# A change to a kernel

A Trainium2 kernel in raw Bass. Each change is traced through the code before it is run; then its result is given, and at the end why.

## The inputs

From the reference program:

~~~python
kernel_name = 'mk_xattn_seq_d2_seqx_r8_2ecdf2'
~~~

The reference program's inputs, by name, type and shape:

~~~text
x: float32 [64, 128, 128]
ctx_1024: float32 [64, 77, 128]
mask_Bx1xSxS2_ff0: float32 [64, 1, 128, 77]
mask_1x1xSxS2_ff0: float32 [1, 1, 128, 77]
mask_1xSxS2_bk1: bool [1, 128, 77]
L0_xattn_ln1_w: float32 [128]
L0_xattn_ln2_w: float32 [128]
L0_xattn_Wq: float32 [128, 1024]
L0_xattn_Wk: float32 [128, 256]
L0_xattn_Wv: float32 [128, 256]
L0_xattn_Wo: float32 [1024, 128]
L0_xattn_Wgate: float32 [128, 512]
L0_xattn_Wup: float32 [128, 512]
L0_xattn_Wdown: float32 [512, 128]
L1_xattn_position_encoding: float32 [1, 512, 128]
L1_xattn_content_bias: float32 [16, 64]
L1_xattn_position_bias: float32 [16, 64]
L1_xattn_segment_encoding: float32 [2, 16, 64]
L1_xattn_segment_bias: float32 [16, 64]
L1_xattn_Wq: float32 [128, 16, 64]
L1_xattn_Wk: float32 [128, 16, 64]
L1_xattn_Wv: float32 [128, 16, 64]
L1_xattn_Wr: float32 [128, 16, 64]
L1_xattn_Wo: float32 [128, 16, 64]
L1_xattn_ln1_gamma: float32 [128]
L1_xattn_ln1_beta: float32 [128]
L1_xattn_W1: float32 [128, 512]
L1_xattn_b1: float32 [512]
L1_xattn_W2: float32 [512, 128]
L1_xattn_b2: float32 [128]
L1_xattn_ln2_gamma: float32 [128]
L1_xattn_ln2_beta: float32 [128]
~~~

## The kernel

This version passes the check below. Parts that the changes do not touch are left out, as marked.

~~~python
from contextlib import ExitStack
import concourse.bass as bass
from concourse import mybir
F32 = mybir.dt.float32
F32R = mybir.dt.float32r
U8 = mybir.dt.uint8
ALU = mybir.AluOpType
ACT = mybir.ActivationFunctionType
AX = mybir.AxisListType
B, S, C, H = 64, 128, 77, 128
NH, D = 16, 64
CC = NH // 2
GKV = 4
FF = 512
FC = FF // 128
J = S + C - 1
CW1 = C + 1
BANKS = [(0, 6), (6, 11), (11, 16)]
Z_HEADS = [(0, 3), (3, 6), (6, 9), (9, 12), (12, 15), (15, 16)]
BANK = 512
S_BANKS = (6, 7, 0, 1)
SCALE = 1.0 / 8.0
EPS0, EPS1 = 1e-6, 1e-12
LATER_SHAPES = {"wr1": [128, NH * D], "pos": [128, J], "small": [128, 5, CC], "wqT": [128, CC, H], "wkT": [128, CC, H],
                "ctxT": [128, B, C], "wv1": [128, NH * D], "w1": [128, FF], "b1": [128, FC], "seg": [128, C],
                "cmask": [128, C], "wo1": [128, CC, H], "w2": [128, FC, H], "rows": [128, 5, H]}
LATER = len(LATER_SHAPES)
def at_least(eng, sem, value):
    if isinstance(value, int) and value <= 0:
        return
    eng.wait_ge(sem, value)
def upto_last(count):
    return min(count, B) if isinstance(count, int) else count
def dma_after(sp, sem, value):
    if isinstance(value, int):
        at_least(sp, sem, value)
    else:
        sp.wait_ge(sem, value)
        sp.nop(nofuse=True)
def by_pairs(eng, first, end, step):
    with eng.Fori(first // 2, end // 2) as half:
        for k in range(2):
            step(2 * half + (first % 2 + k), (first + k) % 2)
def active(b):
    return not isinstance(b, int) or 0 <= b < B
def steady_and_last(eng, step):
    for t in range(3):
        step(t, t % 2)
    by_pairs(eng, 3, B - 3, step)
    for t in range(B - 3, B + 2):
        step(t, t % 2)
def product_of_parts(nc, out, stationary, moving):
    (sh, sl), (mh, ml) = stationary, moving
# ... lines 54 to 59 stand in the diff
    return ap.unsqueeze(2).to_broadcast([ap.shape[0], ap.shape[1], n])
def layer0(nc, d, x1T, ident, ps, halfneg, load_later):
    with ExitStack() as ctx:
        def sb(name, shape, dt=F32):
            return ctx.enter_context(nc.sbuf_tensor("l0_" + name, shape, dt))
        def sem(name):
            return ctx.enter_context(nc.semaphore("l0_" + name))
        wq = sb("wq", [128, NH * D])
        wkv = sb("wkv", [128, 2 * GKV * D])
        wo = sb("wo", [128, CC, H])
        wgu = sb("wgu", [128, 2 * FF])
        wd = sb("wd", [128, FC, H])
        lns = sb("lns", [128, 2])
        rope_q = sb("rope_q", [128, 2 * D])
        rope_k = sb("rope_k", [C, 2 * D])
        XC = [sb(f"XC{p}", [128, 2, H]) for p in range(2)]
        XT = [sb(f"XT{p}", [128, S]) for p in range(2)]
        CT = [sb(f"CT{p}", [128, C]) for p in range(2)]
        XS = [[sb(f"XS{p}{n}", [128, S], F32R) for n in "hl"] for p in range(2)]
        CS = [[sb(f"CS{p}{n}", [128, C], F32R) for n in "hl"] for p in range(2)]
        wqs = [sb(f"wq{n}", [128, NH * D], F32R) for n in "hl"]
        wkvs = [sb(f"wkv{n}", [128, 2 * GKV * D], F32R) for n in "hl"]
        MK = [sb(f"MK{p}", [128, C]) for p in range(2)]
        XR = [sb(f"XR{p}", [128, H]) for p in range(2)]
        sq = sb("sq", [128, 2, H])
        ss = sb("ss", [128, 2])
        ms = sb("ms", [128, 2])
        rstd = [sb(f"rstd{p}", [128, 2]) for p in range(2)]
        KS = sb("KS", [C, GKV * D])
        KA = sb("KA", [C, GKV * D])
        KB = sb("KB", [C, GKV * D])
        VA = [sb(f"VA{p}", [C, GKV, D]) for p in range(2)]
        QE = sb("QE", [128, NH * D])
        QA = sb("QA", [128, NH, D])
        QB = sb("QB", [128, NH, D])
        QT = sb("QT", [128, CC, S])
        KT = sb("KT", [128, 2, 2, C])
        P = sb("P", [128, NH, C])
        MX = sb("MX", [128, NH])
        PT = sb("PT", [C, NH, S])
        RS = sb("RS", [128, NH])
        AT = sb("AT", [128, CC, S])
        XP = [sb(f"XP{p}", [128, H]) for p in range(2)]
        sq2 = sb("sq2", [128, H])
        ss2 = sb("ss2", [128, 1])
        ms2 = sb("ms2", [128, 1])
        rs2 = sb("rs2", [128, 1])
        HN = sb("HN", [128, H])
        HNT = sb("HNT", [128, S])
        TH = sb("TH", [128, FF])
        SG = sb("SG", [128, FF])
        HT = sb("HT", [128, FC, S])
        w_first, w_rest = sem("w_first"), sem("w_rest")
        x_in = [sem(f"x_in{p}") for p in range(2)]
        mk_in = [sem(f"mk_in{p}") for p in range(2)]
        xr_in = [sem(f"xr_in{p}") for p in range(2)]
        w_scaled, w_high, w_split = sem("w_scaled"), sem("w_high"), sem("w_split")
        x_high, x_split = sem("x_high"), sem("x_split")
        pads = sem("pads")
        squared, summed, mean_ready, rstd_ready = (sem(n) for n in ("squared", "summed", "mean_ready", "rstd_ready"))
        q_ready, q_out, kv_ready, kv_out = (sem(n) for n in ("q_ready", "q_out", "kv_ready", "kv_out"))
        q_sin, q_cos, q_roped, k_parts, k_roped = (sem(n) for n in ("q_sin", "q_cos", "q_roped", "k_parts", "k_roped"))
        qt_ready, kt_ready, qt_out, kt_out = sem("qt_ready"), sem("kt_ready"), sem("qt_out"), sem("kt_out")
        s_ready, s_masked, s_max, s_centred, p_ready = (sem(n) for n in ("s_ready", "s_masked", "s_max", "s_centred", "p_ready"))
        pt_ready, pt_out = sem("pt_ready"), sem("pt_out")
        sum_ready, sum_inv, p_normed = sem("sum_ready"), sem("sum_inv"), sem("p_normed")
        pv_ready, at_out, wo_ready, xp_ready = sem("pv_ready"), sem("at_out"), sem("wo_ready"), sem("xp_ready")
        sq2_ready, mean2_ready, rstd2_ready, hn_ready = (sem(n) for n in ("sq2_ready", "mean2_ready", "rstd2_ready", "hn_ready"))
        hnt_ready, hnt_out, gate_ready, up_ready = (sem(n) for n in ("hnt_ready", "hnt_out", "gate_ready", "up_ready"))
        tanh_ready, silu_ready, ht_ready = sem("tanh_ready"), sem("silu_ready"), sem("ht_ready")
        down_ready, x1t_out = sem("down_ready"), sem("x1t_out")
        block = ctx.enter_context(nc.Block())
        @block.sync
        def _(sp):
            def load(b, p):
                dma_after(sp, squared, b - 1)
                dma_after(sp, x_split, b - 1)
                sp.dma_start(XC[p][:, 0, :], d["x"][b, :, :]).then_inc(x_in[p], 16)
                sp.dma_start(XC[p][0:C, 1, :], d["ctx"][b, :, :]).then_inc(x_in[p], 16)
                sp.dma_start(XT[p][:, :], d["xT"][b, :, :]).then_inc(x_in[p], 16)
# ... lines 140 to 165 left out
            by_pairs(sp, 4, B, both)
            load_residual(B - 1, 1)
        @block.tensor
        def _(pe):
# ... lines 170 to 206 left out
            def scores(f, k):
                if k == 0:
                    pe.wait_ge(kt_out, f + 1)
                    at_least(pe, at_out, 2 * f)
                pe.wait_ge(qt_out, 2 * f + k + 1)
                for c in range(4 * k, 4 * k + 4):
                    mm = nc.tensor.matmul(ps[:, S_BANKS[c // 2], (c % 2) * 2 * C:(c % 2 + 1) * 2 * C], QT[:, c, :],
                                          KT[:, k, :, :].rearrange("p u c -> p (u c)"), start=True, stop=True)
                mm.then_inc(s_ready, 1)
# ... lines 216 to 241 left out
            def step(t, p):
                if active(t):
                    transpose_probs(t)
                    weigh_values(t, p, 0)
                    weigh_values(t, p, 1)
                if active(t + 1):
                    transpose_k(t + 1)
                if active(t - 2):
                    down(t - 2, p)
                if active(t + 1):
                    transpose_q(t + 1, 0)
                    transpose_q(t + 1, 1)
                if active(t + 1):
                    scores(t + 1, 0)
                if active(t - 1):
                    transpose_normed(t - 1)
                if active(t + 1):
                    scores(t + 1, 1)
                if active(t - 1):
                    gate(t - 1)
                    up(t - 1)
                if active(t + 2):
                    project_kv(t + 2, p)
                    project(t + 2, p)
                if active(t):
                    project_out(t)
# ... lines 268 to 273 left out
            steady_and_last(pe, step)
        @block.scalar
        def _(act):
            def split_high(f, p):
# ... lines 278 to 280 left out
                nc.scalar.copy(XS[p][0][:, :], XT[p][:, :])
                nc.scalar.copy(CS[p][0][:, :], CT[p][:, :]).then_inc(x_high, 1)
            def probs_evict(m):
                at_least(act, pv_ready, 2 * m)
                for g, bank in enumerate((6, 7, 0, 1)):
                    act.wait_ge(pt_ready, 4 * m + g + 1)
                    nc.scalar.copy(PT[:, 4 * g:4 * g + 4, :], ps[0:C, bank, :].rearrange("c (n q) -> c n q", n=4)).then_inc(pt_out, 1)
            def attn_evict(m):
                at_least(act, wo_ready, m)
                for k in range(2):
                    act.wait_ge(pv_ready, 2 * m + k + 1)
                    nc.scalar.copy(AT[:, 4 * k:4 * k + 4, :], ps[:, 6 + k, :].rearrange("c (n q) -> c n q", n=4)).then_inc(at_out, 1)
            def k_evict(f):
                at_least(act, s_ready, 2 * f)
                act.wait_ge(kt_ready, f + 1)
                for u in range(2):
                    h = slice(64 * u, 64 * u + 64)
                    last = nc.scalar.copy(KT[h, :, u, :], ps[h, 2, 0:2 * C].rearrange("p (a c) -> p a c", a=2))
                last.then_inc(kt_out, 1)
            def qt_evict(f, k):
                act.wait_ge(qt_ready, 2 * f + k + 1)
                nc.scalar.copy(QT[:, 4 * k:4 * k + 4, :], ps[:, k, :].rearrange("c (n q) -> c n q", n=4)).then_inc(qt_out, 1)
            def x1_evict(e):
                act.wait_ge(down_ready, e + 1)
                nc.scalar.copy(x1T[:, e, :], ps[:, 3, 0:S]).then_inc(x1t_out, 1)
# ... lines 306 to 309 left out
            def normed_evict(e):
                act.wait_ge(hnt_ready, e + 1)
                at_least(act, up_ready, e)
                nc.scalar.copy(HNT[:, :], ps[:, 5, 0:S]).then_inc(hnt_out, 1)
# ... lines 314 to 334 left out
            def step(t, p):
                if active(t):
                    probs_evict(t)
                    attn_evict(t)
                if active(t + 1):
                    k_evict(t + 1)
                if active(t - 2):
                    x1_evict(t - 2)
                if active(t + 1):
                    qt_evict(t + 1, 0)
                    qt_evict(t + 1, 1)
                if active(t - 1):
                    normed(t - 1, 1 - p)
                    normed_evict(t - 1)
                    tanh(t - 1)
                if active(t + 1):
                    exps(t + 1, 0)
                if active(t + 2):
                    kv_evict(t + 2, p)
                if active(t + 1):
                    exps(t + 1, 1)
                if active(t + 2):
                    q_evict(t + 2, p, 0)
                    q_evict(t + 2, p, 1)
                if active(t + 3):
                    split_high(t + 3, 1 - p)
# ... lines 361 to 363 left out
            nc.scalar.copy(wqs[0][:, :], wq[:, :])
            nc.scalar.copy(wkvs[0][:, :], wkv[:, :]).then_inc(w_high, 1)
# ... lines 366 to 368 left out
            steady_and_last(act, step)
        @block.vector
        def _(dve):
            def mask_max(f, p):
# ... lines 373 to 375 left out
                for k in range(2):
                    dve.wait_ge(s_ready, 2 * f + k + 1)
# ... lines 378 to 432 left out
            def step(t, p):
                if active(t + 1):
                    mask_max(t + 1, 1 - p)
                    normalise(t + 1)
                if active(t - 1):
                    silu(t - 1)
                if active(t + 2):
                    rope(t + 2)
                if active(t):
                    residual(t, p)
                if active(t + 3):
                    mean_squares(t + 3, 1 - p)
# ... lines 445 to 461 left out
            steady_and_last(dve, step)
        @block.gpsimd
        def _(pool):
# ... lines 465 to 492 left out
            def split_low(f, p):
                pool.wait_ge(x_high, f + 1)
                nc.gpsimd.tensor_tensor(XS[p][1][:, :], XT[p][:, :], XS[p][0][:, :], ALU.subtract)
# ... lines 496 to 500 left out
            def step(t, p):
                if active(t + 1):
                    centre(t + 1)
                if active(t + 2):
                    rope_keys(t + 2)
                    rope_cos(t + 2)
                if active(t):
                    rstd_mlp(t)
                if active(t + 3):
                    rstd_x(t + 3, 1 - p)
                    split_low(t + 3, 1 - p)
# ... lines 512 to 516 left out
            steady_and_last(pool, step)
# ... lines 518 to 520 left out
        def sb(name, shape, dt=F32):
            return ctx.enter_context(nc.sbuf_tensor("pr_" + name, shape, dt))
# ... lines 523 to 624 left out
            last.then_inc(pb_ready, 1)
            for u, h in halves:
                nc.gpsimd.tensor_copy(WB[h, :, u, 0:H], wqT[h, :, :])
                last = nc.gpsimd.tensor_copy(WB[h, :, u, H], cb[h, :])
            last.then_inc(wb_ready, 1)
def position_terms(nc, t, bd, x1T, ps):
    GM, WT, U = t["GM"], t["WT"], t["U"]
    with ExitStack() as ctx:
        def sb(name, shape, dt=F32):
            return ctx.enter_context(nc.sbuf_tensor("pt_" + name, shape, dt))
        def sem(name):
            return ctx.enter_context(nc.semaphore("pt_" + name))
        xq = [sb(f"xq{p}", [128, 2, B]) for p in range(2)]
        ev = [sb(f"ev{j}", [128, NH, CW1]) for j in range(4)]
        xq_ready, g_ready, w_added, u_added, u_added_v = (sem(n) for n in ("xq_ready", "g_ready", "w_added", "u_added", "u_added_v"))
        stored = [sem(f"stored{j}") for j in range(4)]
        POOL_HEADS = BANKS[1][1]
        block = ctx.enter_context(nc.Block())
        def loop(eng, step):
            for j in range(4):
                step(j, j)
            with eng.Fori(1, S // 8) as four:
                for j in range(4):
                    step(4 * four + j, j)
        @block.scalar
        def _(act):
            def step(k, j):
                at_least(act, g_ready, 3 * (k - 1))
                nc.scalar.copy(xq[j % 2][:, :, :], x1T[:, :, bass.ds(2 * k, 2)].rearrange("p b s -> p s b")).then_inc(xq_ready, 1)
            loop(act, step)
        @block.tensor
        def _(pe):
            def step(k, j):
                pe.wait_ge(xq_ready, k + 1)
                at_least(pe, w_added, 3 * (k - 1))
                for g, (a, z) in enumerate(BANKS):
                    nc.tensor.matmul(ps[:, 3 * (j % 2) + g, 0:(z - a) * CW1], xq[j % 2][:, :, :].rearrange("p s b -> p (s b)"),
                                     GM[:, a:z, bass.ds(S - 2 - 2 * k, CW1)], start=True, stop=True).then_inc(g_ready, 1)
            loop(pe, step)
        @block.vector
        def _(dve):
            def step(k, j):
                at_least(dve, stored[j], 8 * (k - j))
                for g, (a, z) in enumerate(BANKS):
                    dve.wait_ge(g_ready, 3 * k + g + 1)
                    nc.vector.tensor_tensor(ev[j][:, a:z, :], ps[:, 3 * (j % 2) + g, 0:(z - a) * CW1].rearrange("p (n c) -> p n c", c=CW1),
                                            WT[:, a:z, bass.ds(S - 2 - 2 * k, CW1)], ALU.add).then_inc(w_added, 1)
                dve.wait_ge(w_added, 3 * k + 3)
                nc.vector.tensor_tensor(ev[j][:, POOL_HEADS:, :], ev[j][:, POOL_HEADS:, :], U[:, POOL_HEADS:, :], ALU.add) \
                    .then_inc(u_added_v, 1)
            loop(dve, step)
        @block.gpsimd
        def _(pool):
            def step(k, j):
                pool.wait_ge(w_added, 3 * k + 2)
                nc.gpsimd.tensor_tensor(ev[j][:, 0:POOL_HEADS, :], ev[j][:, 0:POOL_HEADS, :], U[:, 0:POOL_HEADS, :], ALU.add) \
                    .then_inc(u_added, 1)
            loop(pool, step)
        @block.sync
        def _(sp):
            def step(k, j):
                dma_after(sp, u_added, k + 1)
                dma_after(sp, u_added_v, k + 1)
                for s in range(2):
                    sp.dma_start(bd[:, 2 * k + s, :], ev[j][64 * s:64 * s + 64, :, :].rearrange("b n c -> b (n c)")).then_inc(stored[j], 16)
            loop(sp, step)
            for j in range(4):
                sp.wait_ge(stored[j], 32 * (S // 8))
def layer1(nc, d, t, bd, out, x1T, ident, ps, halfneg):
    MT, DW, DC, ctxT = t["MT"], t["DW"], t["DC"], t["ctxT"]
    with ExitStack() as ctx:
        def sb(name, shape, dt=F32):
            return ctx.enter_context(nc.sbuf_tensor("l1_" + name, shape, dt))
        def sem(name):
            return ctx.enter_context(nc.semaphore("l1_" + name))
        wv, wo, w1, w2, b1, rows, seg8, nm, w_in = (t[n] for n in ("wv1", "wo1", "w1", "w2", "b1", "rows", "seg", "cmask", "later_in"))
        seg = sb("seg", [128, C])
        XT = [sb(f"XT{p}", [128, S]) for p in range(2)]
        CS = [[sb(f"CS{p}{n}", [128, C], F32R) for n in "hl"] for p in range(2)]
        wvs = [sb(f"wv{n}", [128, NH * D], F32R) for n in "hl"]
# ... lines 705 to 711 stand in the diff
        MX = sb("MX", [128, NH])
        PT = sb("PT", [C, NH, S])
        RS = sb("RS", [128, NH])
        AT = sb("AT", [128, CC, S])
        Y = sb("Y", [128, 2, H])
        st = sb("st", [128, 2, 6])
        mv = sb("mv", [128, 2, 2])
        ve = sb("ve", [128, 2])
        rs = sb("rs", [128, 2])
        NRM = sb("NRM", [128, 2, H])
        Z1 = sb("Z1", [128, H])
        ZB = [sb(f"ZB{p}", [128, H]) for p in range(2)]
        ZT = sb("ZT", [128, S])
        HT = sb("HT", [128, FC, S])
        OUT = [sb(f"OUT{p}", [128, H]) for p in range(2)]
        bd_in = [sem(f"bd_in{p}") for p in range(2)]
        stored = [sem(f"stored{p}") for p in range(2)]
        names = ("w_high w_split c_split seg_ready xt_ready dd_ready ds_ready t_seg bd_masked t_ready z_ready z_out v_ready v_out s_ready s_added s_max "
                 "s_centred p_ready pt_ready pt_out sum_ready sum_inv p_normed pv_ready at_out wo_ready "
                 "y_ready stat1 var1 rstd1 nrm1 z1_ready zb_ready zt_ready zt_out h_ready ht_out down_ready "
                 "w_ready stat2 var2 rstd2 nrm2 out_ready").split()
        e = {n: sem(n) for n in names}
        block = ctx.enter_context(nc.Block())
        @block.sync
        def _(sp):
            def load(b, p):
                dma_after(sp, e["t_ready"], b - 1)
                v = bd[b, :, :].rearrange("(k s) e -> s k e", s=2)
                for s in range(2):
                    w = NH * CW1 - 1
                    sp.dma_start(BD[p][s:128:2, :, :].rearrange("q n c -> q (n c)")[:, 0:w], v[s, :, 1 - s:1 - s + w]).then_inc(bd_in[p], 16)
            load(0, 0)
            load(1, 1)
            def store(b, p):
                dma_after(sp, e["out_ready"], b + 1)
                sp.dma_start(out[b, :, :], OUT[p][:, :]).then_inc(stored[p], 16)
            def step(b, p):
                load(b, p)
                store(b - 5, 1 - p)
            for b in range(2, 5):
                load(b, b % 2)
            step(5, 1)
            by_pairs(sp, 6, B, step)
            for b in range(B - 5, B):
                store(b, b % 2)
            for p in range(2):
                sp.wait_ge(stored[p], 16 * (B // 2))
        @block.tensor
        def _(pe):
            def rows_and_segments(f, p):
                at_least(pe, e["zt_out"], f - 1)
                at_least(pe, e["ds_ready"], f + 1)
                if active(f):
                    mm = nc.tensor.transpose(ps[:, 3, 128:256], XT[p][:, :], ident[:, :])
                if active(f + 1):
                    pe.wait_ge(e["xt_ready"], f + 2)
# ... lines 768 to 791 stand in the diff
                pe.wait_ge(e["c_split"], f + 1)
                for k in range(2):
                    product_of_parts(nc, ps[0:C, 4 + k, :], [a[:, :] for a in CS[p]], [w[:, k * 512:(k + 1) * 512] for w in wvs]) \
                        .then_inc(e["v_ready"], 1)
            def transpose_probs(m):
                pe.wait_ge(e["ds_ready"], m + 2)
                for g, bank in enumerate((3, 4, 5, 3)):
                    pe.wait_ge(e["p_normed"], 3 * m + min(g + 1, 3))
                    if g == 1:
                        pe.wait_ge(e["v_out"], 2 * (m + 1))
                    if g == 3:
                        pe.wait_ge(e["pt_out"], 4 * m + 1)
                    for n in range(4 * g, 4 * g + 4):
                        mm = nc.tensor.transpose(ps[0:C, bank, (n % 4) * S:(n % 4 + 1) * S], P[:, n, :], ident[:, :])
                    mm.then_inc(e["pt_ready"], 1)
            def weigh_values(m, p, k):
                pe.wait_ge(e["pt_out"], 4 * m + 2 + 2 * k)
                for c in range(4 * k, 4 * k + 4):
                    for u in range(2):
                        mm = nc.tensor.matmul(ps[64 * u:64 * u + 64, 4 + k, (c % 4) * S:(c % 4 + 1) * S], VA[p][:, 2 * c + u, :],
                                              PT[:, 2 * c + u, :], start=True, stop=True)
                mm.then_inc(e["pv_ready"], 1)
            def project_out(m):
                pe.wait_ge(e["at_out"], 2 * (m + 1))
                at_least(pe, e["w_ready"], m - 1)
                for c in range(CC):
                    mm = nc.tensor.matmul(ps[:, 7, 0:H], AT[:, c, :], wo[:, c, :], start=(c == 0), stop=(c == CC - 1))
                mm.then_inc(e["wo_ready"], 1)
            def transpose_normed(b):
                pe.wait_ge(e["z1_ready"], b + 1)
                nc.tensor.transpose(ps[:, 3, 0:S], Z1[:, :], ident[:, :]).then_inc(e["zt_ready"], 1)
            def up(b):
                pe.wait_ge(e["zt_out"], b + 1)
                at_least(pe, e["ht_out"], b)
                for k in range(FC):
                    mm = nc.tensor.matmul(ps[:, 6, k * S:(k + 1) * S], w1[:, k * 128:(k + 1) * 128], ZT[:, :], start=True, stop=True)
                mm.then_inc(e["h_ready"], 1)
            def down(b):
                pe.wait_ge(e["ht_out"], b + 1)
                pe.wait_ge(e["y_ready"], upto_last(b + 2))
                at_least(pe, e["w_ready"], b)
# ... lines 833 to 850 stand in the diff
                    down(t - 2)
                if active(t - 1):
                    up(t - 1)
                if active(t + 1):
# ... lines 855 to 867 stand in the diff
                if not isinstance(f, int) or f >= 2:
                    act.wait_ge(e["dd_ready"], f)
# ... lines 870 to 882 stand in the diff
                for g, bank in enumerate((3, 4, 5, 3)):
                    act.wait_ge(e["pt_ready"], 4 * m + g + 1)
                    nc.scalar.copy(PT[:, 4 * g:4 * g + 4, :], ps[0:C, bank, :].rearrange("c (n q) -> c n q", n=4)).then_inc(e["pt_out"], 1)
            def attn_evict(m):
                at_least(act, e["wo_ready"], m)
                for k in range(2):
                    act.wait_ge(e["pv_ready"], 2 * m + k + 1)
                    nc.scalar.copy(AT[:, 4 * k:4 * k + 4, :], ps[:, 4 + k, :].rearrange("c (n q) -> c n q", n=4)).then_inc(e["at_out"], 1)
            def normed_evict(b):
                act.wait_ge(e["zt_ready"], b + 1)
                at_least(act, e["h_ready"], b)
                nc.scalar.copy(ZT[:, :], ps[:, 3, 0:S]).then_inc(e["zt_out"], 1)
            def exps(f):
                for k, (a, z) in enumerate(BANKS):
                    act.wait_ge(e["s_centred"], 3 * f + k + 1)
                    nc.scalar.activation(P[:, a:z, :], P[:, a:z, :], ACT.Exp).then_inc(e["p_ready"], 1)
            def relu(b):
                act.wait_ge(e["h_ready"], b + 1)
                at_least(act, e["down_ready"], b)
                for k in range(FC):
                    last = nc.scalar.activation(HT[:, k, :], ps[:, 6, k * S:(k + 1) * S], ACT.Relu, bias=b1[:, k:k + 1])
                last.then_inc(e["ht_out"], 1)
            def values_evict(f, p):
                at_least(act, e["pv_ready"], 2 * (f - 1))
# ... lines 907 to 918 stand in the diff
                if active(t + 1):
                    exps(t + 1)
                if active(t - 1):
                    relu(t - 1)
                if active(t + 1):
# ... lines 924 to 936 stand in the diff
                dve.wait_ge(e["t_seg"], f + 1)
                dve.wait_ge(e["bd_masked"], f + 1)
                nc.vector.tensor_tensor(T[:, :, :], T[:, :, :], BD[p][:, :, 0:C], ALU.add).then_inc(e["t_ready"], 1)
            def add_max(f):
                at_least(dve, e["pt_ready"], 4 * f)
                at_least(dve, e["s_centred"], 3 * f)
                dve.wait_ge(e["t_ready"], f + 1)
                for k, (a, z) in enumerate(BANKS):
                    dve.wait_ge(e["s_ready"], 3 * f + k + 1)
                    nc.vector.tensor_tensor(P[:, a:z, :], ps[:, k, 0:(z - a) * C].rearrange("p (n c) -> p n c", c=C),
                                            T[:, a:z, :], ALU.add).then_inc(e["s_added"], 1)
                    dve.wait_ge(e["s_added"], 3 * f + k + 1)
                    nc.vector.tensor_reduce(MX[:, a:z], P[:, a:z, :], AX.X, ALU.max).then_inc(e["s_max"], 1)
            def rows_and_segments(f, p):
                dve.wait_ge(e["dd_ready"], f + 2)
                if active(f + 1):
                    at_least(dve, e["t_seg"], f + 1)
                    last = nc.vector.tensor_tensor(DS[:, :], ps[:, 3, 0:NH], DC[:, :], ALU.add)
                if active(f):
                    at_least(dve, e["y_ready"], f - 1)
                    last = nc.vector.tensor_copy(X1[p][:, :], ps[:, 3, 128:256])
                last.then_inc(e["ds_ready"], 1)
            def normalise(f, k):
                a, z = BANKS[k]
                dve.wait_ge(e["p_ready"], 3 * f + k + 1)
                at_least(dve, e["p_normed"], 3 * f)
                nc.vector.tensor_reduce(RS[:, a:z], P[:, a:z, :], AX.X, ALU.add).then_inc(e["sum_ready"], 1)
                dve.wait_ge(e["sum_ready"], 3 * f + k + 1)
                nc.vector.reciprocal(RS[:, a:z], RS[:, a:z]).then_inc(e["sum_inv"], 1)
                dve.wait_ge(e["sum_inv"], 3 * f + k + 1)
                nc.vector.tensor_tensor(P[:, a:z, :], P[:, a:z, :], bcast_last(RS[:, a:z], C), ALU.mult).then_inc(e["p_normed"], 1)
            def mlp_residual(b, p):
                dve.wait_ge(e["down_ready"], b + 1)
                dve.wait_ge(e["zb_ready"], b + 1)
                nc.vector.tensor_tensor(Y[:, 1, :], ps[:, 7, 0:H], ZB[p][:, :], ALU.add).then_inc(e["w_ready"], 1)
            def attn_residual(m, p):
                dve.wait_ge(e["wo_ready"], m + 1)
                nc.vector.tensor_tensor(Y[:, 0, :], ps[:, 7, 0:H], X1[p][:, :], ALU.add).then_inc(e["y_ready"], 1)
            def norms(m, p):
                which = [(k, b) for k, b in ((0, m), (1, m - 2)) if active(b)]
                stat, var, rstd, nrm = ([e[f"{n}{k + 1}"] for k in range(2)] for n in ("stat", "var", "rstd", "nrm"))
                for k, b in which:
                    dve.wait_ge((e["y_ready"], e["w_ready"])[k], b + 1)
                    at_least(dve, stat[k], 2 * b)
                    nc.vector.bn_stats(st[:, k, :], Y[:, k, :]).then_inc(stat[k], 1)
                for k, b in which:
                    dve.wait_ge(stat[k], 2 * b + 1)
                    dve.nop(nofuse=True)
                    nc.vector.bn_aggr(mv[:, k, :], st[:, k, :]).then_inc(stat[k], 1)
                for k, b in which:
                    dve.wait_ge(stat[k], 2 * b + 2)
                    nc.vector.tensor_scalar(ve[:, k:k + 1], mv[:, k, 1:2], EPS1, None, ALU.add).then_inc(var[k], 1)
                for k, b in which:
                    nc.vector.scalar_tensor_tensor(NRM[:, k, :], Y[:, k, :], mv[:, k, 0:1], rows[:, 3 * k, :],
                                                   ALU.subtract, ALU.mult).then_inc(nrm[k], 1)
                for k, b in which:
                    if k == 0:
                        at_least(dve, e["zt_ready"], b)
                        at_least(dve, e["zb_ready"], b)
                        to, done = Z1, e["z1_ready"]
                    else:
                        at_least(dve, stored[p], 8 * (b - p))
                        to, done = OUT[p], e["out_ready"]
                    dve.wait_ge(nrm[k], b + 1)
                    dve.wait_ge(rstd[k], b + 1)
                    nc.vector.scalar_tensor_tensor(to[:, :], NRM[:, k, :], rs[:, k:k + 1], rows[:, 3 * k + 1, :],
                                                   ALU.mult, ALU.add).then_inc(done, 1)
            def step(t, p):
                if active(t + 1):
                    add_max(t + 1)
                if active(t - 2):
                    mlp_residual(t - 2, p)
                if active(t + 1):
                    normalise(t + 1, 0)
                if active(t + 1) or active(t + 2):
                    rows_and_segments(t + 1, 1 - p)
                if active(t + 1):
                    normalise(t + 1, 1)
                    normalise(t + 1, 2)
                if active(t):
                    attn_residual(t, p)
                norms(t, p)
                if active(t + 2):
                    add_positions(t + 2, p)
# ... lines 1021 to 1027 left out
            steady_and_last(dve, step)
        @block.gpsimd
        def _(pool):
# ... lines 1031 to 1035 left out
            def segments(f):
                pool.wait_ge(e["ds_ready"], f + 1)
                at_least(pool, e["s_added"], 3 * f)
# ... lines 1039 to 1052 left out
            def step(t, p):
                if active(t + 1):
                    centre(t + 1)
                if active(t + 2):
                    segments(t + 2)
                if active(t):
                    rstd(0, t)
                if active(t - 2):
                    rstd(1, t - 2)
                if active(t):
                    residual_bias(t, p)
                if active(t + 3):
                    context_low(t + 3, 1 - p)
                    masked_positions(t + 3, 1 - p)
# ... lines 1067 to 1070 left out
            steady_and_last(pool, step)
def build(nc, d, out):
    with ExitStack() as ctx:
        def sb(name, shape, dt=F32):
            return ctx.enter_context(nc.sbuf_tensor(name, shape, dt))
        ps = ctx.enter_context(nc.psum_tensor("ps", [128, 8, BANK], F32))
        bd = nc.dram_tensor("bd_scratch", [B, S, NH * CW1], F32, kind="Internal").ap()
# ... lines 1078 to 1080 left out
        x1T = sb("x1T", [128, B, S])
# ... lines 1082 to 1093 left out
        def load_later(eng):
            for n, shape in LATER_SHAPES.items():
                eng.dma_start(t[n][tuple(slice(None) for _ in shape)], d[n].partition_broadcast(128) if n == "rows" else d[n]) \
                    .then_inc(t["later_in"], 16)
        layer0(nc, d, x1T, ident, ps, halfneg, load_later)
        t.update(MT=sb("MT", [128, NH, H + 1]), DW=sb("DW", [128, NH]), DC=sb("DC", [128, NH]))
# ... lines 1100 to 1105 left out
def layouts(i):
# ... lines 1107 to 1115 left out
    d["mask"] = a["mask_Bx1xSxS2_ff0"].reshape(B, S, C)
# ... lines 1117 to 1144 left out
def kernel(**inputs):
# ... lines 1146 to 1153 left out
    out = nc.dram_tensor("out_0_dram", (B, S, H), F32, kind="ExternalOutput").ap()
# ... lines 1155 to 1157 left out
~~~

## The check

Each version is built for the chip and then run in the instruction-level simulator with its race detector on. The run must end, and the outputs must be finite and agree with the reference within bounds. A version can fail by a data race, a semaphore race, a deadlock, NaN or inf, wrong values, a read of memory that it has not written, or a refusal by the build. The simulator fills memory that was never written with NaN and refuses most reads of bytes that still belong to an earlier tile.

## Change 1, to the kernel above

~~~diff
--- before.py
+++ after.py
@@ -54,6 +54,14 @@
     nc.tensor.matmul(out, sh, ml, start=True, stop=False)
     nc.tensor.matmul(out, sl, mh, start=False, stop=False)
     return nc.tensor.matmul(out, sh, mh, start=False, stop=True)
+def steady_and_last_by_fours(eng, step):
+    for t in range(5):
+        step(t, t % 4)
+    with eng.Fori(1, (B - 4) // 4) as four:
+        for k in range(1, 5):
+            step(4 * four + k, k % 4)
+    for t in range(B - 3, B + 2):
+        step(t, t % 4)
 def bcast_mid(ap, n):
     return ap.unsqueeze(1).to_broadcast([ap.shape[0], n, ap.shape[1]])
 def bcast_last(ap, n):
@@ -705,7 +713,7 @@
         BD = [sb(f"BD{p}", [128, NH, CW1]) for p in range(2)]
         DS = sb("DS", [128, NH])
         T = sb("T", [128, NH, C])
-        Z = sb("Z", [128, NH, 2, C])
+        Z = [sb(f"folded{q}", [128, NH, 2, C]) for q in range(2)]
         X1 = [sb(f"X1{p}", [128, H]) for p in range(2)]
         VA = [sb(f"VA{p}", [C, NH, D]) for p in range(2)]
         P = sb("P", [128, NH, C])
@@ -768,24 +776,23 @@
                     mm = nc.tensor.matmul(ps[:, 3, 0:NH], XT[1 - p][:, :], DW[:, :], start=True, stop=True)
                 mm.then_inc(e["dd_ready"], 1)
             def fold_context(f, part):
-                if part == 0:
-                    at_least(pe, e["s_added"], 3 * f)
+                at_least(pe, e["s_added"], 3 * (f - 1 + part))
+                if part == 1:
+                    pe.wait_ge(e["z_out"], 3 * f + 3)
                 for k in range(3):
-                    if part == 1:
-                        pe.wait_ge(e["z_out"], 3 * f + k + 1)
                     a, z = Z_HEADS[3 * part + k]
                     for n in range(a, z):
                         w = 2 * C
                         mm = nc.tensor.matmul(ps[:, k, (n - a) * w:(n - a + 1) * w], MT[:, n, 0:H],
                                               ctxT[:, bass.ds(f, 2), :].rearrange("p b c -> p (b c)"), start=True, stop=True)
                     mm.then_inc(e["z_ready"], 1)
-            def scores(f, p):
-                if p == 0:
+            def scores(f, p, q):
+                if p == 0 or active(f + 1):
                     pe.wait_ge(e["z_out"], 3 * f + 6)
                 else:
                     pe.wait_ge(e["s_added"], 3 * f)
                 for k, (a, z) in enumerate(BANKS):
-                    nc.tensor.matmul(ps[:, k, 0:(z - a) * C], XT[p][:, :], Z[:, a:z, p, :],
+                    nc.tensor.matmul(ps[:, k, 0:(z - a) * C], XT[p][:, :], Z[q][:, a:z, p, :],
                                      start=True, stop=True).then_inc(e["s_ready"], 1)
             def values(f, p):
                 at_least(pe, e["at_out"], 2 * f)
@@ -833,18 +840,17 @@
                 for k in range(FC):
                     mm = nc.tensor.matmul(ps[:, 7, 0:H], HT[:, k, :], w2[:, k, :], start=(k == 0), stop=(k == FC - 1))
                 mm.then_inc(e["down_ready"], 1)
-            def step(t, p):
+            def step(t, j):
+                p = j % 2
                 if active(t):
                     transpose_probs(t)
-                if p == 1 and active(t + 1):
-                    fold_context(t + 1, 1)
                 if active(t):
                     weigh_values(t, p, 0)
                     weigh_values(t, p, 1)
                 if active(t - 1):
                     transpose_normed(t - 1)
                 if active(t + 1):
-                    scores(t + 1, 1 - p)
+                    scores(t + 1, 1 - p, (j + 1) % 4 // 2)
                 if active(t + 1) or active(t + 2):
                     rows_and_segments(t + 1, 1 - p)
                 if active(t - 2):
@@ -855,13 +861,15 @@
                     values(t + 1, 1 - p)
                 if active(t):
                     project_out(t)
+                if p == 1 and active(t + 3):
+                    fold_context(t + 3, 0)
                 if p == 0 and active(t + 2):
-                    fold_context(t + 2, 0)
+                    fold_context(t + 2, 1)
             pe.wait_ge(w_in, 16 * LATER)
             pe.wait_ge(e["w_split"], 1)
             for t in range(-3, 0):
-                step(t, t % 2)
-            steady_and_last(pe, step)
+                step(t, t % 4)
+            steady_and_last_by_fours(pe, step)
         @block.scalar
         def _(act):
             def fetch(f, p):
@@ -870,13 +878,13 @@
                     act.wait_ge(e["v_ready"], 2 * (f - 1))
                 nc.scalar.copy(XT[p][:, :], x1T[:, f, :])
                 nc.scalar.copy(CS[p][0][:, :], ctxT[:, f, :]).then_inc(e["xt_ready"], 1)
-            def fold_evict(f, part):
+            def fold_evict(f, part, q):
                 if part == 0:
-                    at_least(act, e["s_ready"], 3 * f)
+                    at_least(act, e["s_ready"], 3 * (f - 2))
                 for k in range(3 * part, 3 * part + 3):
                     a, z = Z_HEADS[k]
                     act.wait_ge(e["z_ready"], 3 * f + k + 1)
-                    nc.scalar.copy(Z[:, a:z, :, :].rearrange("p n b c -> p (n b c)"), ps[:, k % 3, 0:(z - a) * 2 * C]) \
+                    nc.scalar.copy(Z[q][:, a:z, :, :].rearrange("p n b c -> p (n b c)"), ps[:, k % 3, 0:(z - a) * 2 * C]) \
                         .then_inc(e["z_out"], 1)
             def probs_evict(m):
                 at_least(act, e["pv_ready"], 2 * m)
@@ -907,12 +915,10 @@
                 for k in range(2):
                     act.wait_ge(e["v_ready"], 2 * f + k + 1)
                     nc.scalar.copy(VA[p][:, 8 * k:8 * k + 8, :], ps[0:C, 4 + k, :].rearrange("c (n d) -> c n d", d=D)).then_inc(e["v_out"], 1)
-            def step(t, p):
+            def step(t, j):
+                p = j % 2
                 if active(t):
                     probs_evict(t)
-                if p == 1 and active(t + 1):
-                    fold_evict(t + 1, 1)
-                if active(t):
                     attn_evict(t)
                 if active(t - 1):
                     normed_evict(t - 1)
@@ -924,13 +930,15 @@
                     values_evict(t + 1, 1 - p)
                 if active(t + 3):
                     fetch(t + 3, 1 - p)
+                if p == 1 and active(t + 3):
+                    fold_evict(t + 3, 0, (j + 3) % 4 // 2)
                 if p == 0 and active(t + 2):
-                    fold_evict(t + 2, 0)
+                    fold_evict(t + 2, 1, (j + 2) % 4 // 2)
             act.wait_ge(w_in, 16 * LATER)
             nc.scalar.copy(wvs[0][:, :], wv[:, :]).then_inc(e["w_high"], 1)
             for t in range(-3, 0):
-                step(t, t % 2)
-            steady_and_last(act, step)
+                step(t, t % 4)
+            steady_and_last_by_fours(act, step)
         @block.vector
         def _(dve):
             def add_positions(f, p):
~~~

### Trace

1. The diff in order.
- New `steady_and_last_by_fours(eng, step)`: five static trips, a loop over `four` in 1..14 with four trips each, then five static trips. It passes `t % 4`.
- `Z` becomes a list of two SBUF buffers `l1_folded0` and `l1_folded1`, each [128, 16, 2, 77] fp32.
- PE `fold_context`: the `s_added` wait now covers both parts, and the three `z_out` waits of part 1 become one. Banks 0 to 2.
- PE `scores`: takes `q`, reads `Z[q]`, and its wait condition changes.
- PE `step(t, j)`: `p = j % 2`. Part 1 moves from the middle of odd steps to the end of even steps, and part 0 moves to the end of odd steps for `t + 3`.
- ACT `fold_evict`: takes `q`, waits `s_ready >= 3 * (f - 2)`, writes `Z[q]`. Its calls move likewise.
- PE and ACT both use the new driver and `t % 4` in the prologue.

2. Loop coverage. `range(5)` gives t = 0..4. `Fori(1, (B - 4) // 4)` is `Fori(1, 15)`, so four = 1..14; t = 4·four + k with k = 1..4 runs 5..8 at first and 57..60 last. Then `range(B - 3, B + 2)` gives 61..65. Every t from 0 to 65 occurs once, as in `steady_and_last` (0..2, 3..60, 61..65). Inside the loop j = k % 4 equals t % 4. `active` is True for a symbolic t; at t = 60 the furthest index is t + 3 = 63, and at t = 5 the lowest is 3, so nothing goes out of range. Python's `-3 % 4` is 1, `-2 % 4` is 2, `-1 % 4` is 3, so the prologue parity is right.

3. Which folds happen? PE: t=-3 (p=1) fold(0,0); t=-2 fold(0,1); t=-1 fold(2,0); t=0 fold(2,1); t=1 fold(4,0); t=59 fold(62,0); t=60 fold(62,1). At t=61, `active(64)` is False, and at t=62 likewise. That is 32 pairs, so `z_ready` and `z_out` end at 192. ACT has the same conditions with the same f and part, so the sequence matches. `bass.ds(62, 2)` ends at 64, inside ctxT.

4. Do `q` values agree? Evict part 0 uses `(j + 3) % 4 // 2`: t=-3, j=1 gives 0 for f=0; t=-1, j=3 gives 1 for f=2; t=1, j=1 gives 0 for f=4. Part 1 uses `(j + 2) % 4 // 2`: t=-2 gives 0, t=0 gives 1, t=2 gives 0. Scores use `(j + 1) % 4 // 2`: f=0 (j=3) 0; f=1 (j=0) 0; f=2 (j=1) 1; f=3 (j=2) 1; f=62 (j=1) 1; f=63 (j=2) 1. All equal (f % 4) // 2. Index closed.

5. Banks 0 to 2: can a fold overwrite scores before VectorE has read them? The line is `at_least(pe, e["s_added"], 3 * (f - 1 + part))`. fold(f,0) comes at t = f-3, after scores(f-2); scores 0..f-2 give 3(f-1) additions. fold(2,0) needs 3, which scores(0) supplies. fold(f,1) comes after scores(f-1) and needs 3f: fold(2,1) needs 6, fold(62,1) needs 186. Exact in each case.

6. Can part 1 overwrite part 0 before ScalarE has read it? `pe.wait_ge(e["z_out"], 3 * f + 3)` precedes all three groups: for f=2 it is 9, six from pair 0 plus three of part 0. The removed per-k waits are weaker than this one. ScalarE instructions carry `.then_inc(e["z_out"], 1)` on the reading copy itself, so the count means completed reads.

7. Can scores overwrite a fold not yet evicted? Even f waits `3 * f + 6`: f=2 needs 12, both parts of its own pair. Odd f with `active(f + 1)` also waits 3f+6: f=1 needs 9, which is fold(2,0) evicted; f=3 needs 15, fold(4,0) evicted; f=61 needs 189. f=63 has no following fold and waits `s_added >= 189`, scores(62) read. For the other odd f, VectorE's read of scores(f-1) is covered by the wait in fold(f+1,0), earlier on the same queue. No pair of engines meets in a bank.

8. Reuse of `Z[q]`: does eviction of pair f overwrite what scores of pair f-4 still read? `at_least(act, e["s_ready"], 3 * (f - 2))`: scores(f-4) and scores(f-3) are the last readers, and all scores up to f-3 give 3(f-2). f=4 waits 6; f=62 waits 180. The increment sits on the matmul, and the Trainium skill's TensorE page says matmuls complete in program order, so the count proves the reads ended. The write before first read follows from step 7: scores(0) waits `z_out >= 6`.

9. Deadlock at the start. ACT t=-3: fetch(0), evict (0,0); PE t=-3: fold(0,0) needs nothing but loaded weights. PE t=-2: its segment matmul waits `xt_ready >= 1`, supplied by fetch(0), then fold(0,1) waits `z_out >= 3`. PE t=-1: scores(0) needs 6, supplied at the end of ACT t=-2. fold(2,0) then needs `s_added >= 3`, from add_max(0) on VectorE, which needs scores(0) and its position terms only. The vector and pool prologue lines are left out, but the diff leaves them alone.

10. ACT t=-1 must reach evict(2,0). Before it are exps(0), values_evict(0) and fetch(2), which waits `dd_ready >= 2`. PE issues rows_and_segments(0), giving dd_ready 2, and values(0) in t=-1 ahead of the fold. So evict(2,0) is reached, `z_out` becomes 9, and scores(1) in PE t=0 proceeds.

11. Middle trip, t=9 (p=1). PE: scores(10) needs 36, reached by evict(10,1) at the end of ACT t=8. PE ends with fold(12,0), needing `s_added >= 33`: add_max(10), first in VectorE's step 9, needing `pt_ready >= 40` from transpose_probs(9), already issued. ACT step 9 before evict(12,0) needs of PE's step 9 only work issued before the fold, among it up(8), values(10) and rows giving dd_ready 12 for fetch(12). Evict waits `s_ready >= 30`, scores(9). PE t=10: transpose_probs(10) waits `pt_out >= 41` for its last group, from probs_evict(10), which follows evict(12,0) on ACT. scores(11) needs 39, already met. The even step ends with fold(12,1), needing `s_added >= 36` and z_out 39. No cycle.

12. Removed neighbours. The old part 1 fold stood between transpose_probs and weigh_values. weigh_values still has `pt_out >= 4 * m + 2 + 2 * k`, and P's overwrite still has `pt_ready >= 4 * f` in add_max. XT[p] is overwritten by fetch(f) after `dd_ready >= f`, whose matmul follows scores(f-2) on PE. No moved wait carried an order that another access needs.

13. Names and space. `sb("folded0")` avoids the existing `Z1`. Growth is 16·2·77·4 = 9856 bytes per partition. Layer 1's own buffers come to about 79.3 KB with it, x1T 32768, the later weights 48225, MT 8256, and at most about 31 KB if GM, WT and U stay: roughly 200300 of about 212,800 bytes, though some allocation lines are left out. Operands are of the old kinds: each matmul stays in one bank, w = 154 columns, at most 3·154 = 462 floats.

14. Weighing. The riskiest new access is evict part 0 into `Z[q]` against the scores two pairs back, closed by `s_ready >= 3 * (f - 2)`; next is scores of odd f over the early fold, closed by `z_out >= 3 * f + 6`. Nothing found fails; the forecast is a pass, with unseen allocations as the main residue.

Verdict before the run: it passes the check (chance of passing: 93 in 100).

### Result

The version passed the check.

## Why change 1 passed

A near version failed with a data race:

~~~text
PsumBankConflict: PSUM bank conflict (core 0): Activation READ(ps) and the earlier PE WRITE(ps) both use PSUM bank 0, partitions 0-31, and nothing orders them: the earlier instruction is PE instruction #4806 and engine Activation is only synchronized with PE instructions through #4797.
Prior Instruction I-3352 :  PE Matmult out=[dt.float32@ps_set+154:[[4096, 128], [1, 154]]] in=[dt.float32@ctxT_set:[[4928, 128], [1, 154]], dt.float32@MT_set+1290:[[2064, 128], [1, 128]]] start_tensor_calc=True stop_tensor_calc=True tile_size=(128, 128) tile_position=(0, 0) 
[cut]
~~~

From that version to this one:

~~~diff
--- before.py
+++ after.py
@@ -778,4 +778,6 @@
             def fold_context(f, part):
                 at_least(pe, e["s_added"], 3 * (f - 1 + part))
+                if part == 1:
+                    pe.wait_ge(e["z_out"], 3 * f + 3)
                 for k in range(3):
                     a, z = Z_HEADS[3 * part + k]
~~~

The fragile place is PSUM banks 0 to 2, which `fold_context` uses twice for one pair. `fold_context(f, 0)` and `fold_context(f, 1)` both write `ps[:, k, ...]` for k = 0, 1, 2, and `fold_evict` copies them out from `ps[:, k % 3, ...]`. Part 1 may write only after ScalarE has copied part 0. The line that secures this is `pe.wait_ge(e["z_out"], 3 * f + 3)`: six copies per pair of earlier folds make 3f, and three copies of part 0 make 3f + 3. The increment sits on the copy itself. From f = 2 on, `scores` of f - 1 has already waited on PE for the same count (3(f - 1) + 6 = 3f + 3), so only pair 0 rests on this line alone.

The near version lacks just that wait. What remains, `at_least(pe, e["s_added"], 3 * (f - 1 + part))`, counts VectorE's reads of scores and says nothing of ScalarE's copies. The message shows the result: an Activation read of `ps` in bank 0 against a PE matmul from `ctxT` and `MT`, a fold, with Activation synchronised only through PE instruction #4797 while the write is #4806. The write is part 1 of pair 0: `ctxT_set` carries no offset, and `MT_set+1290` is head 10 (10 · 129), in `Z_HEADS[3]`. The reading instruction is not shown, but the numbers fit the part 0 copy of bank 0: counting one per matmul back from head 10 at #4806, over head 9, the one `DW` matmul and heads 8 to 3, #4797 is head 2, which raises the first `z_ready`. The Trainium skill's PSUM page gives the rule: two engines must not use one bank and quadrant at once.

On a chip. No chip run of this version is shown, and a pass in the simulator leaves that open.

The trace in hindsight. The forecast was right. Step 6 decided it: it quoted the `z_out` wait, counted 9 for f = 2 (six from pair 0, three from part 0), and named the overwrite that the near version then showed. The near version showed it at f = 0, whose count of 3 stands in step 9; at f = 2 the wait in scores(1) already gives 9. Steps 5, 7 and 8 close the other risks with counts that hold on recount: 3(f - 1) and 3f additions, 12 for f = 2, 189 for f = 61, 180 for f = 62.

In step 13, "Layer 1's own buffers come to about 79.3 KB" holds on recount: all of layer 1's allocation lines are printed, in the code or the diff, and they sum to 79252 bytes. The allocation lines left out are those of other parts, as the step says, and the build's acceptance settles space. The growth of 9856 bytes is right.

The pass also settles the start-up doubt of steps 9 and 10, where vector and pool lines were left out.

To carry over. When two parts of a computation take turns in the same PSUM banks and are moved apart in a software pipeline, check that the waits before the second part's writes cover the copies by the engine that copies the first part out, not only the reads of another reader.
